# A change to a kernel

A Trainium2 kernel in raw Bass. Each change is traced through the code before it is run; then its result is given, and at the end why.

## The inputs

From the reference program:

~~~python
kernel_name = 'mk_perceiver_d1_seqx_r4_7192e1'
~~~

The reference program's inputs, by name, type and shape:

~~~text
x: float32 [8, 64, 256]
ctx_1024: float32 [8, 1601, 256]
L0_xattn_Wq: float32 [256, 256]
L0_xattn_bq: float32 [256]
L0_xattn_Wk: float32 [256, 256]
L0_xattn_bk: float32 [256]
L0_xattn_Wv: float32 [256, 256]
L0_xattn_bv: float32 [256]
L0_xattn_Wo: float32 [256, 256]
L0_xattn_bo: float32 [256]
L0_attn_Wq: float32 [256, 256]
L0_attn_bq: float32 [256]
L0_attn_Wk: float32 [256, 256]
L0_attn_bk: float32 [256]
L0_attn_Wv: float32 [256, 256]
L0_attn_bv: float32 [256]
L0_ffn_centroids: float32 [8, 256]
L0_ffn_routing_bias: float32 [8]
L0_ffn_Wfc_r: float32 [8, 1024, 256]
L0_ffn_Wproj_r: float32 [8, 256, 1024]
L0_ffn_Wfc_sh: float32 [2, 1024, 256]
L0_ffn_Wproj_sh: float32 [2, 256, 1024]
~~~

## The kernel

This version passes the check below. Parts that the changes do not touch are left out, as marked.

~~~python
from contextlib import ExitStack
import concourse.bass as bass
from concourse import mybir
ALU = mybir.AluOpType
ACT = mybir.ActivationFunctionType
AX_X = mybir.AxisListType.X
F32 = mybir.dt.float32
F32R = mybir.dt.float32r
U32 = mybir.dt.uint32
P = 128
D = 256
C = D // P
B, SQ, KV = 8, 64, 1601
T = B // 2
N = B * SQ
F = 1024
J = F // P
SHARED, ROUTED, TOP = 2, 8, 2
KT = -(-KV // P)
KREM = KV - (KT - 1) * P
BANK = 512
SCH = -(-KV // BANK)
TG = -(-KT // 4)
STEP_W = C * P + D
EPS = 1e-5
SCALE = 1.0 / 16.0
# ... lines 27 to 32 stand in the diff
UNITS = 2 * SHARED * J
XWQT, XWKT, XWVT, XWO, AWQ, AWK, AWVT = range(7)
XBQ, XBK, XBV, ABQ, ABK, CENT = range(6)
NCOLS = CENT + ROUTED
EARLY_W = (5, 0, 0)
def scols(ch):
    return slice(ch * BANK, min(KV, (ch + 1) * BANK))
def plan():
    order = []
    for t in range(T - 1):
        c = t - 1
        chain = (lambda *names: [(name, c) for name in names]) if c >= 0 else (lambda *names: [])
# ... lines 45 to 53 left out
    order += [("T", t, 0), ("T", t, 1), ("xn3T", c - 1), ("T", t, 2), ("mixT", c), ("T", t, 3), ("proj", c),
              ("norm2", c), ("split", 0), ("W", t, 0, 3), ("split", 1), ("W", t, 3, 5), ("split", 2), ("xn2T", c),
              ("W", t, 5, 7), ("split", 3), ("tq", c), ("W", t, 7, 9), ("sc", c), ("exp2", c), ("split", 4),
              ("W", t, 9, 10), ("v", c), ("lead", 0), ("split", 5), ("W", t, 10, 11), ("lead", 1),
              ("W", t, 11, KT), ("split", 6), ("probT", c), ("lead", 2), ("split", 7), ("unit", 0),
              ("mixT", t), ("z", c), ("unit", 1),
              ("proj", t), ("norm3", c),
              ("unit", 2), ("norm2", t), ("split", 8), ("unit", 3), ("xn3T", c), ("xn2T", t),
              ("split", 9), ("unit", 4), ("tq", t), ("split", 10), ("unit", 5), ("sc", t), ("split", 11), ("unit", 6),
              ("exp2", t), ("v", t), ("unit", 7), ("split", 12), ("split", 13), ("probT", t), ("route", 0),
              ("unit", 8), ("split", 14), ("z", t), ("route", 1), ("unit", 9), ("norm3", t), ("split", 15),
              ("route", 2), ("unit", 10), ("xn3T", t), ("unit", 11), ("route", 3), ("sigmoid", ),
              ("top2", ), ("indices", ),
# ... lines 67 to 75 stand in the diff
        def sb(name, shape, dt=F32, stack=whole):
            return stack.enter_context(nc.sbuf_tensor(name, shape, dt))
        def sem(name):
            return whole.enter_context(nc.semaphore(name))
        ident = sb("ident", [P, P])
        mask = sb("mask", [P, P])
        neghalf = sb("neghalf", [P, T])
        tri = sb("tri", [P, P])
        ones = sb("ones", [P, P])
        iota8 = sb("iota8", [P, T, ROUTED])
        iota128 = sb("iota128", [P, ROUTED])
        over_no = sb("over_no", [P, OVER, ROUTED])
        zeros = sb("zeros", [P, D])
# ... lines 89 to 91 left out
        xs = sb("xs", [P, T, D])
        xn = sb("xn", [P, T, D])
        xT = sb("xT", [P, C, N])
        xh = sb("xh", [P, C, N], F32R)
        xl = sb("xl", [P, C, N], F32R)
# ... lines 97 to 114 left out
        idxf = sb("idxf", [P, T, TOP])
        hot = sb("hot", [P, TOP, T, ROUTED])
        gat = sb("gat", [P, TOP, T, ROUTED])
        chosen = sb("chosen", [P, T, ROUTED])
        before = sb("before", [P, T, ROUTED])
# ... lines 120 to 124 left out
        after = sb("after", [P, OVER, ROUTED])
        expert_f = sb("expert_f", [P, SLOTS])
        expert_of = sb("expert_of", [P, SLOTS], U32)
        base = sb("base", [P, 2, ROUTED])
        row = sb("row", [P, T, ROUTED])
        first = sb("first", [P, T, ROUTED])
        rows_of_f = sb("rows_of_f", [P, TOP, T])
        rows_of = sb("rows_of", [P, TOP, T], U32)
        g2 = sb("g2", [P, TOP, T])
        gap = sb("gap", [P, T])
        hraw = sb("hraw", [P, LEAD, HALF])
        hhi = sb("hhi", [P, LEAD, HALF], F32R)
        hlo = sb("hlo", [P, LEAD, HALF], F32R)
        notes = sb("notes", [P, TOP, T, 2])
# ... lines 139 to 144 stand in the diff
            for i in range(2):
                ctx[i] = sb(f"ctx{i}", [P, 2, KT, D], F32, phase1)
                ctxT[i] = sb(f"ctxT{i}", [P, 2, C, KV], F32, phase1)
            squares = sb("squares", [P, 7, C, D + 1], F32, phase1)
            aq = sb("aq", [P, C, D], F32, phase1)
            wvo = sb("wvo", [P, C, D], F32, phase1)
            a2 = sb("a2", [P, C, D], F32, phase1)
            bcast = sb("bcast", [P, 3, C, P], F32, phase1)
            wrow = sb("wrow", [P, 2, D + 1], F32, phase1)
            product = sb("product", [P, D], F32, phase1)
            qT = sb("qT", [P, C, N], F32, phase1)
# ... lines 156 to 166 left out
        with ExitStack() as shared_phase:
            raw[0] = sb("raw0", [P, J, STEP_W], F32, shared_phase)
            whi[0] = sb("whi0", [P, J, STEP_W], F32R, shared_phase)
            wlo[0] = sb("wlo0", [P, J, STEP_W], F32R, shared_phase)
            raw[1] = sb("raw1", [P, J, STEP_W], F32, shared_phase)
            whi[1] = sb("whi1", [P, J, STEP_W], F32R, shared_phase)
            wlo[1] = sb("wlo1", [P, J, STEP_W], F32R, shared_phase)
        ring, dhi, dlo = [None] * RING, [None, None], [None, None]
        ring[0] = sb("ring0", [P, J, STEP_W])
        dhi[1] = sb("dhi1", [P, J, D], F32R)
        dlo[1] = sb("dlo1", [P, J, D], F32R)
        xrow = sb("xrow", [P, RING, D])
        slot_h = sb("slot_h", [P, 2, BANK])
        slot_hhi = sb("slot_hhi", [P, 2, BANK], F32R)
        slot_hlo = sb("slot_hlo", [P, 2, BANK], F32R)
        ring[1] = sb("ring1", [P, J, STEP_W])
        picked = sb("picked", [P, TOP, T, D])
        y_rows = sb("y_rows", [P, SLOTS, D])
        sb("rest_of_wlo1", [P, (2 * J * STEP_W - TOP * N // P * D) // D - SLOTS, D])
        ring[2] = sb("ring2", [P, J, STEP_W])
        ring[3] = sb("ring3", [P, J, STEP_W])
# ... lines 188 to 193 stand in the diff
        PT = 4
        PO = 6
        CHAIN = 7
        def chain_bank(t):
            return CHAIN if t < T - 1 else PT + 1
        x_in, query_squares_in, squares_in, cols_in, rows_in = (
            sem("x_in"), sem("query_squares_in"), sem("squares_in"), sem("cols_in"), sem("rows_in"))
        ctx_in = [sem("ctx0_in"), sem("ctx1_in")]
        ctxT_in = [[sem("ctxT0_start_in"), sem("ctxT0_rest_in")], [sem("ctxT1_start_in"), sem("ctxT1_rest_in")]]
        raw_in = [sem("raw0_in"), sem("raw1_in")]
        ring_in = [sem(f"ring{b}_in") for b in range(RING)]
        xrow_in, notes_in = [sem(f"xrow{b}_in") for b in range(RING)], sem("notes_in")
        consts = sem("consts")
        pool_own, dve_own = sem("pool_own"), sem("dve_own")
        bcast_ready = sem("bcast_ready")
        fold_ps, fold_act, fold_dve = sem("fold_ps"), sem("fold_act"), sem("fold_dve")
        var_ready, rstd_ready = sem("var_ready"), sem("rstd_ready")
        xn1_ready, xT_ps, xT_sb, q_ps, q_sb = (
            sem("xn1_ready"), sem("xT_ps"), sem("xT_sb"), sem("q_ps"), sem("q_sb"))
        scores_ps, nb_ready, exp_done = sem("scores_ps"), sem("nb_ready"), sem("exp_done")
        probT_ps, probT_act, probT_dve = sem("probT_ps"), sem("probT_act"), sem("probT_dve")
        pv_ps, mix_ready, mixT_ps, mixT_sb = sem("pv_ps"), sem("mix_ready"), sem("mixT_ps"), sem("mixT_sb")
        proj_ps, x1_ready, xn2_ready, xn2T_ps, xn2T_sb = (
            sem("proj_ps"), sem("x1_ready"), sem("xn2_ready"), sem("xn2T_ps"), sem("xn2T_sb"))
        tq_ps, tq_sb, c2_sb = sem("tq_ps"), sem("tq_sb"), sem("c2_sb")
        sc2_ps, sm_ready, nb2_ready, prob2_ready = (
            sem("sc2_ps"), sem("sm_ready"), sem("nb2_ready"), sem("prob2_ready"))
        v_ps, v_sb, prob2T_ps, prob2T_sb = sem("v_ps"), sem("v_sb"), sem("prob2T_ps"), sem("prob2T_sb")
        z_ps, x2_ready, xn3_ready, xn3T_ps, xn3T_sb = (
            sem("z_ps"), sem("x2_ready"), sem("xn3_ready"), sem("xn3T_ps"), sem("xn3T_sb"))
        xh_ready, xl_ready = sem("xh_ready"), sem("xl_ready")
        route_ps, rz_ready, sig_ready, gap_ready, tanh_done = (
            sem("route_ps"), sem("rz_ready"), sem("sig_ready"), sem("gap_ready"), sem("tanh_done"))
        chosen_ready, rank_ps, expert_ready, rows_of_ready = (
            sem("chosen_ready"), sem("rank_ps"), sem("expert_ready"), sem("rows_of_ready"))
        slots_zeroed, notes_blank, scattered, notes_ready, noted = (
            sem("slots_zeroed"), sem("notes_blank"), sem("scattered"), sem("notes_ready"), sem("noted"))
# ... lines 231 to 237 stand in the diff
            sem("slot_down_ps"), sem("result_row_ready"), sem("y_rows_ready"), sem("y_rows_out"))
        slot_hhi_ready, slot_hlo_ready, dhi_ready, dlo_ready = (
            sem("slot_hhi_ready"), sem("slot_hlo_ready"), sem("dhi_ready"), sem("dlo_ready"))
        picked_in = [sem(f"picked{t}_in") for t in range(T)]
        y_ready, y_out = sem("y_ready"), sem("y_out")
        H_BANKS = (0, 1, 4)
        SHARED_BANK = 2
        SLOT_OUT_BANKS, SLOT_X_BANK = (4, 6), 5
        ROUTE_BANK, RANK_BANK = 6, 7
        ORDER = plan()
        NORMS = {item: 2 + n for n, item in enumerate(item for item in ORDER if item[0] in ("proj", "z"))}
        def unit_at(n):
            return (n // J) % SHARED, n % J, n // (SHARED * J)
        block = whole.enter_context(nc.Block())
        @block.sync
        def _(sp):
            sp.dma_start(squares[:, 0:2], squares_d[:, 0:2]).then_inc(query_squares_in, 16)
            sp.dma_start(xs[:, :, :], x_d.rearrange("(t p) d -> p t d", p=P)).then_inc(x_in, 16)
            sp.dma_start(cols[:, :, :], cols_d.rearrange("(c p) n -> p c n", p=P)).then_inc(cols_in, 16)
            def load_ctxT(t):
                if t >= 2:
                    sp.wait_ge(scores_ps, SCH * (t - 1))
                for half, s in enumerate((slice(0, 2 * BANK), slice(2 * BANK, KV))):
                    sp.dma_start(ctxT[t % 2][:, :, :, s],
                                 ctxT_d[2 * t:2 * t + 2, :, s].rearrange("b (c p) k -> p b c k", p=P)
                                 ).then_inc(ctxT_in[t % 2][half], 16)
            def load_ctx(t):
                if t >= 2:
                    sp.wait_ge(pv_ps, t - 1)
                for b in range(2):
                    sp.dma_start(ctx[t % 2][:, b, 0:KT - 1, :],
                                 ctx_d[2 * t + b, 0:(KT - 1) * P].rearrange("(k p) d -> p k d", p=P)
                                 ).then_inc(ctx_in[t % 2], 16)
                    sp.dma_start(ctx[t % 2][0:KREM, b, KT - 1, :],
                                 ctx_d[2 * t + b, (KT - 1) * P:KV]).then_inc(ctx_in[t % 2], 16)
            load_ctxT(0)
            sp.dma_start(squares[:, 2:7], squares_d[:, 2:7]).then_inc(squares_in, 16)
            sp.dma_start(rows[:, :], rows_d.partition_broadcast(P)).then_inc(rows_in, 16)
            load_ctx(0)
            load_ctxT(1)
            for t in range(1, T - 1):
                load_ctxT(t + 1)
                load_ctx(t)
            load_ctx(T - 1)
            sp.dma_start(raw[0][:, :, :], experts_d[0]).then_inc(raw_in[0], 16)
            sp.wait_ge(pv_ps, T - 1)
            sp.wait_ge(scores_ps, SCH * (T - 1))
            sp.dma_start(raw[1][:, :, :], experts_d[1]).then_inc(raw_in[1], 16)
            sp.wait_ge(consts, 7)
# ... lines 287 to 292 stand in the diff
            sp.wait_ge(pv_ps, T)
            load(2, 2)
            load(3, 3)
            sp.wait_ge(wlo_ready, J)
            load(0, 0)
            sp.wait_ge(wlo_ready, 2 * J)
            load(1, 1)
            slots_x = slot_x_d.rearrange("(s p) d -> p s d", p=P)
            def load_rows(b, slot):
                sp.dma_start(xrow[:, b, :], slots_x[:, bass.ds(slot, 1), :].rearrange("p s d -> p (s d)")
                             ).then_inc(xrow_in[b], 16)
            sp.wait_ge(scattered, 16 * TOP * T)
            sp.wait_ge(down_ps, UNITS - J)
            for b in range(RING):
                load_rows(b, b)
            sp.wait_ge(noted, 16 * TOP * T)
            sp.dma_start(slot_notes[:, :, :], notes_d.rearrange("(s p) n -> p s n", p=P)).then_inc(notes_in, 16)
            sp.wait_ge(expert_ready, 1)
            def feed(b, slot):
                expert = sp.value_load(expert_of[0:1, bass.ds(slot, 1)], min_val=0, max_val=ROUTED - 1)
                sp.wait_ge(xrowT_ps, slot - RING + 1)
                load_rows(b, slot)
                sp.wait_ge(slot_hidden_ps, 2 * (slot - RING) + 2)
                sp.wait_ge(dlo_ready, 2 * (slot - RING) + 2)
                load(b, expert)
            with sp.Fori(1, SLOTS // RING) as turn:
                for b in range(RING):
# ... lines 320 to 326 stand in the diff
            for t in range(T):
                sp.wait_ge(y_ready, t + 1)
                sp.dma_start(out_d[t * P:(t + 1) * P, :], xs[:, t, :]).then_inc(y_out, 16)
            sp.wait_ge(y_out, 16 * T)
        @block.gpsimd
        def _(pool):
            own = [0]
            def link(ins):
                own[0] += 1
                ins.then_inc(pool_own, 1)
                pool.wait_ge(pool_own, own[0])
            pool.memset(neghalf[:, :], -0.5).then_inc(consts, 1)
            link(pool.memset(ident[:, :], 0.0))
            pool.affine_select(out=ident[:, :], in_=ident[:, :], compare_op=ALU.not_equal, fill=1.0, base=0,
                               pattern=[[-1, P]], channel_multiplier=1).then_inc(consts, 1)
            pool.memset(ones[:, :], 1.0).then_inc(consts, 1)
            link(pool.memset(mask[:, :], 0.0))
            link(pool.affine_select(out=mask[:, :], in_=mask[:, :], compare_op=ALU.is_ge, fill=MASKED, base=0,
                                    pattern=[[-1, P]], channel_multiplier=1))
# ... lines 346 to 348 left out
            pool.affine_select(out=tri[:, :], in_=tri[:, :], compare_op=ALU.is_ge, fill=0.0, base=-1,
                               pattern=[[1, P]], channel_multiplier=-1).then_inc(consts, 1)
            pool.memset(zeros[:, :], 0.0).then_inc(consts, 1)
            pool.wait_ge(consts, 6)
            link(pool.iota(iota128[:, :], pattern=[[P, ROUTED]], base=0, channel_multiplier=0,
                           allow_small_or_imprecise_dtypes=True))
            link(pool.iota(over_no[:, :, :], pattern=[[1, OVER], [0, ROUTED]], base=0, channel_multiplier=0,
                           allow_small_or_imprecise_dtypes=True))
            link(pool.iota(expert_f[:, :], pattern=[[1, SLOTS]], base=0, channel_multiplier=0,
                           allow_small_or_imprecise_dtypes=True))
            link(pool.memset(blank_notes[:, :, :], 0.0))
            link(pool.iota(blank_notes[:, :, 0], pattern=[[P, SLOTS]], base=TOP * N, channel_multiplier=1,
                           allow_small_or_imprecise_dtypes=True))
            for k in range(TOP):
                link(pool.iota(notes[:, k, :, 0], pattern=[[P, T]], base=k * N, channel_multiplier=1,
                               allow_small_or_imprecise_dtypes=True))
            link(pool.memset(before[:, 0, :], 0.0))
            link(pool.memset(ones8[:, :], 1.0))
            pool.iota(iota8[:, :, :], pattern=[[0, T], [1, ROUTED]], base=0, channel_multiplier=0,
                      allow_small_or_imprecise_dtypes=True).then_inc(consts, 1)
            pool.wait_ge(consts, 7)
            pool.wait_ge(var_ready, 1)
            pool.tensor_tensor(rstd[:, :], veps[:, :], neghalf[:, :], ALU.pow).then_inc(rstd_ready, 1)
            for what, *args in ORDER:
                if what in ("proj", "z"):
                    t, = args
# ... lines 375 to 380 stand in the diff
                for t in range(T):
                    pool.indirect_dma_start(out=slot_x_d,
                                            out_offset=bass.IndirectOffsetOnAxis(ap=rows_of[:, k, t:t + 1], axis=0),
                                            in_=xn[:, t, :], in_offset=None).then_inc(scattered, 16)
            pool.wait_ge(notes_blank, 16)
            pool.wait_ge(notes_ready, 1)
            for k in range(TOP):
                for t in range(T):
                    pool.indirect_dma_start(out=notes_d,
                                            out_offset=bass.IndirectOffsetOnAxis(ap=rows_of[:, k, t:t + 1], axis=0),
                                            in_=notes[:, k, t, :], in_offset=None).then_inc(noted, 16)
# ... lines 392 to 402 stand in the diff
                return pe.matmul(out, lhsT, rhs, start=first, stop=last)
            def fold(b, left, right):
                for m in range(C):
                    for k in range(C):
                        ins = mm(bank(b, m * D, D), squares[:, left, k, m * P:(m + 1) * P],
                                 squares[:, right, k, 0:D], k == 0, k == C - 1)
                ins.then_inc(fold_ps, 1)
            def fold_vec(b, at, left, col):
                for m in range(C):
                    for k in range(C):
                        ins = mm(bank(b, at + m, 1), squares[:, left, k, m * P:(m + 1) * P],
# ... lines 414 to 459 left out
            def transpose_probs(t, g):
# ... lines 461 to 474 left out
                ins.then_inc(probT_ps, 1)
# ... lines 476 to 578 left out
                for c in range(C):
                    for p, (wp, xp) in enumerate(parts):
                        ins = mm(h, wp[w][:, j, c * P:(c + 1) * P], xp[:, c, tok],
                                 c == 0 and p == 0, c == C - 1 and p == len(parts) - 1)
                ins.then_inc(hidden_ps, 1)
            def unit_down(n):
                e, j, half = unit_at(n)
                for p, (hp, wp) in enumerate(((hhi, whi), (hhi, wlo), (hlo, whi))):
                    if hp is hhi:
                        pe.wait_ge(hhi_ready, n + 1)
                    else:
# ... lines 590 to 599 stand in the diff
                    pe.wait_ge(gelu_done, n - LEAD + 1)
                e, j, half = unit_at(n)
                pe.wait_ge(xl_ready, 2 * (half + 1))
                pe.wait_ge(wlo_ready, J * e + j + 1)
                hidden(n, slice(half * HALF, (half + 1) * HALF))
            def unit(n):
                unit_down(n)
                if n + LEAD < UNITS:
                    unit_hidden(n + LEAD)
            def slot_rows(b, n):
                pe.wait_ge(xrow_in[b], 16 * n)
# ... lines 611 to 613 left out
            mine = {"T": transpose_probs, "S": scores, "W": weigh, "mixT": chain_mixT, "proj": chain_proj,
                    "xn2T": chain_xn2T, "tq": chain_tq, "sc": chain_scores, "v": chain_v,
                    "probT": chain_prob2T, "z": chain_z, "xn3T": chain_xn3T, "lead": unit_hidden,
                    "unit": unit, "route": route, "rank": ranks, "slot_rows": lambda: slot_rows(0, 1)}
# ... lines 618 to 620 left out
            def slot_hidden(b, half):
                for j in range(4 * half, 4 * half + 4):
                    for c in range(C):
                        ins = mm(bank(H_BANKS[half], (j % 4) * P, P), ring[b][:, j, c * P:(c + 1) * P],
# ... lines 625 to 628 left out
                pe.wait_ge(xrowT_sb, slot + 1)
                slot_hidden(b, 0)
            def slot_down(slot, b, half):
                if half == 0:
                    pe.wait_ge(y_rows_ready, slot + 1)
                pe.wait_ge(slot_hlo_ready, 2 * slot + half + 1)
                pe.wait_ge(dlo_ready, 2 * slot + half + 1)
                for j in range(4 * half, 4 * half + 4):
                    h = slice((j % 4) * P, (j % 4 + 1) * P)
                    for p, (hp, wp) in enumerate(((slot_hhi, dhi), (slot_hhi, dlo), (slot_hlo, dhi))):
                        ins = mm(bank(SLOT_OUT_BANKS[b % 2], 0, D), hp[:, half, h], wp[b % 2][:, j, :],
# ... lines 640 to 645 stand in the diff
                if not last:
                    slot_rows(after, n_after)
# ... lines 648 to 653 stand in the diff
            with pe.Fori(0, SLOTS // RING) as turn:
                for b in range(RING):
                    slot_step(turn * RING + b, b, turn + 1)
# ... lines 657 to 662 stand in the diff
            act.activation(aq[:, :, :].rearrange("p c d -> p (c d)"), bank(0), ACT.Copy, scale=SCALE
                           ).then_inc(fold_act, 1)
            for h in range(2):
                act.wait_ge(xT_ps, h + 1)
                act.activation(xT[:, :, 2 * h * P:2 * (h + 1) * P].rearrange("p c (t n) -> p t c n", t=2),
                               bank(PT + h).rearrange("p (t c n) -> p t c n", t=2, c=C), ACT.Copy
                               ).then_inc(xT_sb, 1)
            act.wait_ge(fold_dve, 1)
            for h in range(2):
                act.wait_ge(q_ps, h + 1)
                for c in range(C):
# ... lines 674 to 682 left out
            def probT_copy(t, g):
                if g == 1:
                    return
                act.wait_ge(probT_ps, TG * t + g + 1)
                if g == TG - 1:
# ... lines 688 to 717 left out
            def split(q):
                e, j = q // J, q % J
# ... lines 720 to 723 left out
                if q == J:
                    act.wait_ge(pv_ps, T)
                split_high(j, e % 2)
            def stage(n):
# ... lines 728 to 732 left out
                if n >= LEAD:
                    act.wait_ge(down_ps, n - LEAD + 1)
                act.activation(hhi[:, n % LEAD, :], hraw[:, n % LEAD, :], ACT.Copy).then_inc(hhi_ready, 1)
            def unit(n):
# ... lines 737 to 743 left out
            def gates():
                act.wait_ge(gap_ready, 1)
                act.activation(gap[:, :], gap[:, :], ACT.Tanh, scale=0.5).then_inc(tanh_done, 1)
            def split_down(b, half):
                steps = slice(4 * half, 4 * half + 4)
                act.activation(dhi[b % 2][:, steps, :], ring[b][:, steps, C * P:STEP_W], ACT.Copy
                               ).then_inc(dhi_ready, 1)
            def first_split_down(half):
                act.wait_ge(ring_in[0], 16)
                split_down(0, half)
# ... lines 754 to 760 left out
            mine = {"T": probT_copy, "exp": exps, "xn2T": xn2T_copy, "tq": tq_copy, "exp2": exp2,
                    "probT": prob2T_copy, "xn3T": xn3T_copy, "split": split, "unit": unit,
                    "lead": stage, "sigmoid": route, "gates": gates,
# ... lines 764 to 767 left out
            def slot_features(slot, half):
                act.wait_ge(slot_hidden_ps, 2 * slot + half + 1)
                act.activation(slot_h[:, half, :], bank(H_BANKS[half]), ACT.Gelu).then_inc(slot_gelu, 1)
                act.wait_ge(slot_gelu, 2 * slot + half + 1)
                act.activation(slot_hhi[:, half, :], slot_h[:, half, :], ACT.Copy).then_inc(slot_hhi_ready, 1)
            def slot_step(slot, b, n, last=False):
                slot_features(slot, 1)
                if not last:
# ... lines 776 to 781 left out
            with act.Fori(0, SLOTS // RING) as turn:
                for b in range(RING):
                    slot_step(turn * RING + b, b, turn + 1)
            for b in range(SLOTS % RING):
                slot = SLOTS - SLOTS % RING + b
                slot_step(slot, b, SLOTS // RING + 1, last=slot == SLOTS - 1)
        @block.vector
        def _(dve):
            own = [0]
            def link(ins):
                own[0] += 1
                ins.then_inc(dve_own, 1)
                dve.wait_ge(dve_own, own[0])
            def stats_of(t):
                link(dve.bn_stats(stats[:, t, :], xs[:, t, :]))
                link(dve.bn_aggr(mv[:, t, :], stats[:, t, :]))
                dve.tensor_scalar(veps[:, t:t + 1], mv[:, t, 1:2], EPS, None, ALU.add).then_inc(var_ready, 1)
            def norm(t, ready):
                dve.wait_ge(rstd_ready, ready)
                return dve.tensor_scalar(xn[:, t, :], xs[:, t, :], mv[:, t, 0:1], rstd[:, t:t + 1],
                                         ALU.subtract, ALU.mult)
            def q_dot_bk(out, t, attention):
                return dve.tensor_tensor_reduce(product[:, :], xn[:, t, :], wrow[:, attention, 0:D], 1.0,
                                                wrow[:, attention, D:D + 1], ALU.mult, ALU.add, out)
            dve.wait_ge(x_in, 16)
            for t in range(T):
                ins = dve.bn_stats(stats[:, t, :], xs[:, t, :])
# ... lines 809 to 812 left out
            dve.tensor_scalar(veps[:, :], mv[:, :, 1], EPS, None, ALU.add).then_inc(var_ready, 1)
            dve.wait_ge(consts, 7)
            dve.wait_ge(cols_in, 16)
            for n, col in enumerate((XBK, XBV, ABK)):
                for c in range(C):
                    ins = dve.tensor_scalar(bcast[:, n, c, :], ones[:, :], cols[:, c, col:col + 1], None, ALU.mult)
                ins.then_inc(bcast_ready, 1)
            dve.wait_ge(rstd_ready, 1)
            for t in range(T):
                dve.tensor_scalar(xn[:, t, :], xs[:, t, :], mv[:, t, 0:1], rstd[:, t:t + 1],
                                  ALU.subtract, ALU.mult).then_inc(xn1_ready, 1)
            dve.wait_ge(fold_ps, 2)
            dve.tensor_scalar(wrow[:, 0, :], bank(1, 0, D + 1), SCALE, None, ALU.mult)
            dve.tensor_scalar(vecs[:, 0:C], bank(1, D + 1, C), SCALE, None, ALU.mult).then_inc(fold_dve, 1)
# ... lines 827 to 829 left out
            def max_chunk(t, ch):
                dve.wait_ge(scores_ps, SCH * t + ch + 1)
                ins = dve.tensor_reduce(cmax[:, ch:ch + 1], psum[:, scols(ch)], AX_X, ALU.max)
                if ch == SCH - 1:
                    link(ins)
                    link(dve.tensor_reduce(small[:, 0:1], cmax[:, :], AX_X, ALU.max))
                    link(dve.tensor_tensor(small[:, 1:2], small[:, 0:1], cq[:, t:t + 1], ALU.add))
                    if t >= 1:
                        dve.wait_ge(exp_done, SCH * t)
                    dve.tensor_tensor(nb[:, :], cq[:, t:t + 1], small[:, 1:2], ALU.subtract).then_inc(nb_ready, 1)
# ... lines 840 to 843 left out
            dve.tensor_tensor(mix[:, :], bank(PO, 0, D), rows[:, 0:D], ALU.add).then_inc(fold_dve, 1)
            dve.tensor_scalar(vecs[:, C:2 * C], bank(PO, D, C), SCALE, None, ALU.mult).then_inc(fold_dve, 1)
            dve.tensor_scalar(wrow[:, 1, :], bank(CHAIN, 0, D + 1), SCALE, None, ALU.mult).then_inc(fold_dve, 1)
            def x_bias():
                dve.wait_ge(fold_dve, 2)
                for t in range(T):
                    ins = dve.tensor_tensor(xs[:, t, :], xs[:, t, :], mix[:, :], ALU.add)
                link(ins)
            def probT_copy(t, g):
                if g == 1:
                    dve.wait_ge(probT_ps, TG * t + g + 1)
                    dve.tensor_copy(probT[:, 4 * g:4 * g + 4, :].rearrange("p k n -> p (k n)"),
                                    bank(PT + g % 2)).then_inc(probT_dve, 1)
            def mix_scale(t):
                dve.wait_ge(exp_done, SCH * (t + 1))
                link(dve.tensor_reduce(small[:, 2:3], lsum[:, t % 2, :], AX_X, ALU.add))
                link(dve.reciprocal(linv[:, 0:1], small[:, 2:3]))
                dve.wait_ge(pv_ps, t + 1)
                dve.tensor_scalar(mix[:, :], bank(PO, 0, D), linv[:, 0:1], None, ALU.mult).then_inc(mix_ready, 1)
# ... lines 863 to 866 left out
            def x1_add(t):
                dve.wait_ge(proj_ps, t + 1)
                dve.tensor_tensor(xs[:, t, :], bank(chain_bank(t), 0, D), xs[:, t, :], ALU.add).then_inc(x1_ready, 1)
# ... lines 870 to 875 left out
            def softmax2(t):
                dve.wait_ge(sc2_ps, t + 1)
                dve.wait_ge(c2_sb, t + 1)
                dve.tensor_tensor(sm[:, :], bank(chain_bank(t), 0, P), mask[:, :], ALU.add).then_inc(sm_ready, 1)
                dve.wait_ge(sm_ready, t + 1)
                link(dve.tensor_reduce(small2[:, 0:1], sm[:, :], AX_X, ALU.max))
                link(dve.tensor_tensor(small2[:, 1:2], small2[:, 0:1], c2[:, :], ALU.add))
                dve.tensor_tensor(nb2[:, :], c2[:, :], small2[:, 1:2], ALU.subtract).then_inc(nb2_ready, 1)
            def v_copy(t):
                dve.wait_ge(v_ps, t + 1)
                dve.tensor_tensor(v2[:, :], bank(chain_bank(t), 0, D), rows[:, D:2 * D], ALU.add).then_inc(v_sb, 1)
            def x2_add(t):
# ... lines 888 to 890 left out
                dve.scalar_tensor_tensor(xs[:, t, :], bank(chain_bank(t), 0, D), linv[:, 1:2], xs[:, t, :],
                                         ALU.mult, ALU.add).then_inc(x2_ready, 1)
                dve.wait_ge(x2_ready, t + 1)
                stats_of(t)
            def norm3(t):
                norm(t, NORMS["z", t]).then_inc(xn3_ready, 1)
                dve.wait_ge(xn3_ready, t + 1)
                link(dve.tensor_tensor(xs[:, t, :], xs[:, t, :], xn[:, t, :], ALU.add))
            def split_x(t):
                tok = slice(t * P, (t + 1) * P)
                dve.wait_ge(xh_ready, t + 1)
                dve.tensor_tensor(xl[:, :, tok], xT[:, :, tok], xh[:, :, tok].bitcast(F32), ALU.subtract
# ... lines 903 to 910 left out
            def split_low(q, j, w):
                dve.wait_ge(whi_ready, q + 1)
                dve.tensor_tensor(wlo[w][:, j, :], raw[w][:, j, :], whi[w][:, j, :].bitcast(F32), ALU.subtract
                                  ).then_inc(wlo_ready, 1)
            def stage(n):
                dve.wait_ge(hhi_ready, n + 1)
                dve.tensor_tensor(hlo[:, n % LEAD, :], hraw[:, n % LEAD, :], hhi[:, n % LEAD, :].bitcast(F32),
                                  ALU.subtract).then_inc(hlo_ready, 1)
            def unit(n):
                if n + LEAD < UNITS:
                    stage(n + LEAD)
            def route():
# ... lines 923 to 925 left out
                dve.tensor_tensor(rz[:, 1, :, :], z,
                                  rows[:, 2 * D:2 * D + ROUTED].unsqueeze(1).to_broadcast([P, T, ROUTED]),
                                  ALU.add).then_inc(rz_ready, 1)
            def top2():
                dve.wait_ge(sig_ready, 1)
                sgf = sg[:, :, :, :].rearrange("p a t e -> p (a t e)")
                link(dve.tensor_scalar(sgf, sgf, 1.0, None, ALU.add))
# ... lines 933 to 940 left out
            def mark():
                link(dve.tensor_copy(idxf[:, :, :], idx8[:, :, 0:TOP]))
                for k in range(TOP):
                    ins = dve.tensor_tensor(hot[:, k, :, :], iota8[:, :, :],
                                            idxf[:, :, k:k + 1].to_broadcast([P, T, ROUTED]), ALU.is_equal)
                link(ins)
            def choices():
                link(dve.tensor_tensor(chosen[:, :, :], hot[:, 0, :, :], hot[:, 1, :, :], ALU.add))
                for t in range(1, T):
                    link(dve.tensor_tensor(before[:, t, :], before[:, t - 1, :], chosen[:, t - 1, :], ALU.add))
                dve.tensor_tensor(total[:, :], before[:, T - 1, :], chosen[:, T - 1, :], ALU.add
                                  ).then_inc(chosen_ready, 1)
            def place():
# ... lines 954 to 956 left out
                link(dve.tensor_scalar(over[:, 0, :], count[:, :], P + 0.5, None, ALU.is_gt))
                for most in (2 * P, 3 * P):
                    link(dve.scalar_tensor_tensor(over[:, 0, :], count[:, :], most + 0.5, over[:, 0, :],
                                                  ALU.is_gt, ALU.add))
            def place_experts():
                link(dve.tensor_tensor_scan(over[:, 1, :], ones8[:, :], over[:, 0, :], 0.0, ALU.mult, ALU.add))
                link(dve.tensor_tensor(over[:, 2, :], over[:, 1, :], over[:, 0, :], ALU.subtract))
                link(dve.tensor_scalar(base[:, 0, :], over[:, 2, :], ROUTED - 1.0, float(P), ALU.add, ALU.mult))
                link(dve.tensor_tensor(base[:, 1, :], iota128[:, :], base[:, 0, :], ALU.subtract))
            def place_rows():
                link(dve.tensor_scalar(first[:, :, :], rank[:, :, :], P - 0.5, None, ALU.is_lt))
                link(dve.tensor_tensor(first[:, :, :], first[:, :, :],
                                       base[:, 1, :].unsqueeze(1).to_broadcast([P, T, ROUTED]), ALU.mult))
                link(dve.tensor_tensor(row[:, :, :], rank[:, :, :],
                                       base[:, 0, :].unsqueeze(1).to_broadcast([P, T, ROUTED]), ALU.add))
                link(dve.tensor_tensor(row[:, :, :], row[:, :, :], first[:, :, :], ALU.add))
            def place_tokens():
                for k in range(TOP):
                    ins = dve.tensor_tensor(gat[:, k, :, :], hot[:, k, :, :], row[:, :, :], ALU.mult)
                link(ins)
                link(dve.tensor_reduce(rows_of_f[:, :, :], gat[:, :, :, :], AX_X, ALU.add))
                dve.tensor_copy(rows_of[:, :, :], rows_of_f[:, :, :]).then_inc(rows_of_ready, 1)
            def tables():
                link(dve.tensor_tensor(after[:, :, :], over[:, 1, :].unsqueeze(1).to_broadcast([P, OVER, ROUTED]),
                                       over_no[:, :, :], ALU.is_le))
                link(dve.tensor_reduce(expert_f[:, ROUTED:SLOTS], after[:, :, :], AX_X, ALU.add))
                link(dve.tensor_scalar(expert_f[:, ROUTED:SLOTS], expert_f[:, ROUTED:SLOTS], ROUTED - 1.0, None,
                                       ALU.min))
                dve.tensor_copy(expert_of[:, :], expert_f[:, :]).then_inc(expert_ready, 1)
            def gap_of():
                dve.wait_ge(rows_of_ready, 1)
                for k in range(TOP):
                    ins = dve.tensor_tensor(gat[:, k, :, :], hot[:, k, :, :], sg[:, 0, :, :], ALU.mult)
                link(ins)
                link(dve.tensor_reduce(g2[:, :, :], gat[:, :, :, :], AX_X, ALU.add))
                dve.tensor_tensor(gap[:, :], g2[:, 0, :], g2[:, 1, :], ALU.subtract).then_inc(gap_ready, 1)
            def gates():
                dve.wait_ge(tanh_done, 1)
# ... lines 995 to 1004 stand in the diff
                                ).then_inc(xrowT_sb, 1)
            def split_down(slot, b, half):
                steps = slice(4 * half, 4 * half + 4)
                dve.wait_ge(dhi_ready, 2 * slot + half + 1)
                dve.tensor_tensor(dlo[b % 2][:, steps, :], ring[b][:, steps, C * P:STEP_W],
                                  dhi[b % 2][:, steps, :].bitcast(F32), ALU.subtract).then_inc(dlo_ready, 1)
            mine = {"T": probT_copy, "x_bias": x_bias, "S": max_chunk, "W": weigh, "mixT": mixT_copy, "proj": x1_stats,
                    "norm2": norm2, "norm3": norm3,
                    "tq": c2_dot, "sc": softmax2, "v": v_copy, "z": x2_add, "xn3T": split_x,
                    "split": lambda q: split_low(q, q % J, q // J % 2),
# ... lines 1015 to 1021 stand in the diff
                    mine[what](*args)
            def low_features(slot, half):
# ... lines 1024 to 1032 stand in the diff
                    low_features(slot + 1, 0)
                dve.wait_ge(slot_down_ps, slot + 1)
                dve.wait_ge(notes_in, 16)
                dve.tensor_scalar(y_rows[:, bass.ds(slot, 1), :].rearrange("p s d -> p (s d)"),
                                  bank(SLOT_OUT_BANKS[b % 2], 0, D),
                                  slot_notes[:, bass.ds(slot, 1), 1:2].rearrange("p s n -> p (s n)"), None, ALU.mult
                                  ).then_inc(y_rows_ready, 1)
                if not last:
                    split_down(slot + 1, (b + 1) % RING, 1)
            dve.memset(c2[:, :], 0.0).then_inc(y_rows_ready, 2)
            low_features(0, 0)
            with dve.Fori(0, SLOTS // RING) as turn:
                for b in range(RING):
                    slot_step(turn * RING + b, b)
# ... lines 1047 to 1060 stand in the diff
    from concourse import mybir as mb
    from concourse.bass_utils import run_bass_kernel_spmd
    a = {k: np.asarray(v) for k, v in inputs.items()}
    def up(w):
        return w.reshape(-1, J, P, C, P).transpose(0, 4, 1, 3, 2).reshape(-1, P, J, C * P)
    def down(w):
        return w.reshape(-1, D, J, P).transpose(0, 3, 2, 1)
    squares = np.stack([a["L0_xattn_Wq"].T, a["L0_xattn_Wk"].T, a["L0_xattn_Wv"].T, a["L0_xattn_Wo"],
                        a["L0_attn_Wq"], a["L0_attn_Wk"], a["L0_attn_Wv"].T])
    beside = np.stack([a["L0_xattn_bq"], a["L0_xattn_bk"], a["L0_xattn_bv"], a["L0_xattn_bo"],
                       a["L0_attn_bq"], a["L0_attn_bk"], a["L0_attn_bv"]])
    squares = np.concatenate([squares, beside[:, :, None]], axis=2)
    arrays = {
        "x_in_dram": a["x"].reshape(N, D),
# ... lines 1075 to 1088 left out
    out = nc.dram_tensor("out_dram", (N, D), mb.dt.float32, kind="ExternalOutput").ap()
    slot_x = nc.dram_tensor("slot_x_dram", (SLOTS * P, D), mb.dt.float32, kind="Internal").ap()
    notes = nc.dram_tensor("notes_dram", (SLOTS * P, 2), mb.dt.float32, kind="Internal").ap()
    results = nc.dram_tensor("results_dram", (TOP * N + SLOTS * P, D), mb.dt.float32, kind="Internal").ap()
# ... lines 1093 to 1095 left out
~~~

## The check

Each version is built for the chip and then run in the instruction-level simulator with its race detector on. The run must end, and the outputs must be finite and agree with the reference within bounds. A version can fail by a data race, a semaphore race, a deadlock, NaN or inf, wrong values, a read of memory that it has not written, or a refusal by the build. The simulator fills memory that was never written with NaN and refuses most reads of bytes that still belong to an earlier tile. The race detector takes semaphore waits and drains, with what follows from them, as order. Queue order serves between TensorE's matmuls and transposes, except in the row-tile case below; on another engine it does not order a compute instruction's write after an earlier compute instruction's read, whatever the distance. It also counts as data races, when nothing orders them, two engines on one PSUM bank and 32-partition quadrant, reads included; two matmuls from different row tiles of one tiling mode into one bank and quadrant; and two Pool instructions in which different Q7 cores both read or both write the same 16 partitions, the cores being counted from each operand's start partition. A wait on an engine's compute instruction covers its earlier compute instructions. Most reads of SBUF or PSUM bytes last written under another tensor's name are refused, padding included.

## Change 1, to the kernel above

~~~diff
--- before.py
+++ after.py
@@ -27,6 +27,7 @@
 MASKED = -3.0e38
 OVER = (TOP * N - ROUTED) // P
 SLOTS = ROUTED + OVER
+DIRECT = 2
 RING = 4
 LEAD = 3
 HALF = N // 2
@@ -67,9 +68,9 @@
               ("unit", 12), ("hot", ), ("choices", ), ("unit", 13), ("unit", 14), ("unit", 15), ("rank", ),
               ("place", ), ("place_experts", ), ("unit", 16), ("place_rows", ), ("place_tokens", ),
               ("unit", 17), ("tables", ), ("unit", 18), ("gap", ), ("unit", 19), ("gates", ), ("unit", 20),
-              ("unit", 21), ("unit", 22), ("unit", 23), ("shared_out", 0)]
+              ("unit", 21), ("unit", 22), ("unit", 23)]
     order += [("unit", 24), ("slot_down", 0), ("unit", 25), ("unit", 26), ("slot_down", 1), ("unit", 27),
-              ("unit", 28), ("slot_rows", ), ("unit", 29), ("unit", 30), ("unit", 31), ("shared_out", 1)]
+              ("unit", 28), ("slot_rows", ), ("unit", 29), ("unit", 30), ("unit", 31)]
     return order
 def build(nc, x_d, ctx_d, ctxT_d, squares_d, cols_d, rows_d, experts_d, out_d, slot_x_d, notes_d, results_d):
     with ExitStack() as whole:
@@ -139,6 +140,7 @@
         blank_notes = sb("blank_notes", [P, SLOTS, 2])
         slot_notes = sb("slot_notes", [P, SLOTS, 2])
         result_row = sb("result_row", [P, SLOTS], U32)
+        token_of = sb("token_of", [P, 2, DIRECT])
         with ExitStack() as phase1:
             sb("room_for_expert0", [P, J, STEP_W], F32, phase1)
             ctx, ctxT = [None, None], [None, None]
@@ -188,6 +190,8 @@
         dhi[0] = sb("dhi0", [P, J, D], F32R)
         dlo[0] = sb("dlo0", [P, J, D], F32R)
         xrowT = sb("xrowT", [P, C, P])
+        token_no = sb("token_no", [P, N])
+        places = sb("places", [P, DIRECT, N])
         psum = whole.enter_context(nc.psum_tensor("psum", [P, 8 * BANK], F32))
         def bank(b, lo=0, n=BANK):
             return psum[:, b * BANK + lo:b * BANK + lo + n]
@@ -231,7 +235,9 @@
         whi_ready, wlo_ready = sem("whi_ready"), sem("wlo_ready")
         hidden_ps, gelu_done, hhi_ready, hlo_ready = (
             sem("hidden_ps"), sem("gelu_done"), sem("hhi_ready"), sem("hlo_ready"))
-        down_ps, shared_read = sem("down_ps"), sem("shared_read")
+        down_ps = sem("down_ps")
+        results_zeroed, places_ready, combined_ps = sem("results_zeroed"), sem("places_ready"), sem("combined_ps")
+        picked_summed = sem("picked_summed")
         xrowT_ps, xrowT_sb, slot_hidden_ps, slot_gelu = (
             sem("xrowT_ps"), sem("xrowT_sb"), sem("slot_hidden_ps"), sem("slot_gelu"))
         slot_down_ps, result_row_ready, y_rows_ready, y_rows_out = (
@@ -287,6 +293,8 @@
             sp.dma_start(slot_x_d.rearrange("(s p) d -> p s d", p=P),
                          zeros[:, :].unsqueeze(1).to_broadcast([P, SLOTS, D])).then_inc(slots_zeroed, 16)
             sp.dma_start(notes_d.rearrange("(s p) n -> p s n", p=P), blank_notes[:, :, :]).then_inc(notes_blank, 16)
+            sp.dma_start(results_d[0:TOP * N].rearrange("(s p) d -> p s d", p=P),
+                         zeros[:, :].unsqueeze(1).to_broadcast([P, TOP * T, D])).then_inc(results_zeroed, 16)
             def load(b, expert):
                 sp.dma_start(ring[b][:, :, :], experts_d[bass.ds(expert + SHARED, 1)].rearrange("e p j w -> p (e j) w")
                              ).then_inc(ring_in[b], 16)
@@ -320,7 +328,7 @@
                     feed(b, turn * RING + b)
             for b in range(SLOTS % RING):
                 feed(b, SLOTS - SLOTS % RING + b)
-            sp.wait_ge(y_rows_out, 16 * SLOTS)
+            sp.wait_ge(y_rows_out, 16 * (SLOTS - DIRECT))
             results = results_d[0:TOP * N].rearrange("(k t p) d -> p k t d", k=TOP, p=P)
             for t in range(T):
                 sp.dma_start(picked[:, :, t, :], results[:, :, t, :]).then_inc(picked_in[t], 16)
@@ -375,6 +383,9 @@
                     pool.wait_ge(var_ready, NORMS[what, t])
                     pool.tensor_tensor(rstd[:, t:t + 1], veps[:, t:t + 1], neghalf[:, t:t + 1], ALU.pow
                                        ).then_inc(rstd_ready, 1)
+            pool.wait_ge(probT_ps, TG * T)
+            link(pool.iota(token_no[:, :], pattern=[[1, N]], base=0, channel_multiplier=0,
+                           allow_small_or_imprecise_dtypes=True))
             pool.wait_ge(slots_zeroed, 16)
             pool.wait_ge(rows_of_ready, 1)
             for k in range(TOP):
@@ -392,11 +403,25 @@
             pool.wait_ge(notes_in, 16)
             pool.tensor_copy(result_row[:, :], slot_notes[:, :, 0]).then_inc(result_row_ready, 1)
             pool.wait_ge(result_row_ready, 1)
-            for slot in range(SLOTS):
+            ids = slot_notes[:, SLOTS - DIRECT:SLOTS, 0]
+            link(pool.tensor_scalar(token_of[:, 0, :], ids, N - 0.5, float(N), ALU.is_gt, ALU.mult))
+            link(pool.tensor_tensor(token_of[:, 1, :], ids, token_of[:, 0, :], ALU.subtract))
+            for n in range(DIRECT):
+                pool.tensor_scalar(places[:, n, :], token_no[:, :], token_of[:, 1, n:n + 1], None, ALU.is_equal
+                                   ).then_inc(places_ready, 1)
+            pool.wait_ge(results_zeroed, 16)
+            for slot in range(SLOTS - DIRECT):
                 pool.wait_ge(y_rows_ready, slot + 3)
                 pool.indirect_dma_start(out=results_d,
                                         out_offset=bass.IndirectOffsetOnAxis(ap=result_row[:, slot:slot + 1], axis=0),
                                         in_=y_rows[:, slot, :], in_offset=None).then_inc(y_rows_out, 16)
+            for t in range(2, T):
+                pool.wait_ge(picked_in[t], 16)
+                for k in range(TOP):
+                    ins = pool.tensor_tensor(xs[:, t, :], xs[:, t, :], picked[:, k, t, :], ALU.add)
+                    if k < TOP - 1:
+                        link(ins)
+                ins.then_inc(picked_summed, 1)
         @block.tensor
         def _(pe):
             def mm(out, lhsT, rhs, first, last):
@@ -590,10 +615,9 @@
                         pe.wait_ge(hlo_ready, n + 1)
                     for tile in range(2):
                         first = (e, j, p, tile) == (0, 0, 0, 0)
-                        last = (e, j, p) == (SHARED - 1, J - 1, 2)
                         ins = pe.matmul(bank(SHARED_BANK + half, tile * D, D),
                                         hp[:, n % LEAD, tile * P:(tile + 1) * P], wp[e][:, j, C * P:STEP_W],
-                                        start=first, stop=last, skip_group_check=True)
+                                        start=first, stop=False, skip_group_check=True)
                 ins.then_inc(down_ps, 1)
             def unit_hidden(n):
                 if n >= LEAD:
@@ -640,6 +664,14 @@
                                  (j, p) == (0, 0), (j, p) == (J - 1, 2))
                 if half == 1:
                     ins.then_inc(slot_down_ps, 1)
+            def combine(n):
+                slot = SLOTS - DIRECT + n
+                pe.wait_ge(places_ready, n + 1)
+                pe.wait_ge(y_rows_ready, slot + 3)
+                for t in range(T):
+                    pe.matmul(bank(SHARED_BANK + t // 2, (t % 2) * D, D), places[:, n, t * P:(t + 1) * P],
+                              y_rows[:, slot, :], start=False, stop=n == DIRECT - 1, skip_group_check=True
+                              ).then_inc(combined_ps, 1)
             def slot_step(slot, b, n, last=False):
                 slot_hidden(b, 1)
                 after, n_after = (b + 1) % RING, n + (b + 1) // RING
@@ -648,6 +680,8 @@
                 slot_down(slot, b, 0)
                 if not last:
                     slot_start(slot + 1, after, n_after)
+                else:
+                    combine(0)
                 slot_down(slot, b, 1)
             pe.wait_ge(gelu_done, UNITS)
             slot_start(0, 0, 1)
@@ -657,6 +691,7 @@
             for b in range(SLOTS % RING):
                 slot = SLOTS - SLOTS % RING + b
                 slot_step(slot, b, SLOTS // RING + 1, last=slot == SLOTS - 1)
+            combine(DIRECT - 1)
         @block.scalar
         def _(act):
             act.wait_ge(fold_ps, 1)
@@ -995,10 +1030,6 @@
                 for k in range(TOP):
                     ins = dve.tensor_scalar(notes[:, k, :, 1], gap[:, :], 0.5 - k, 0.5, ALU.mult, ALU.add)
                 ins.then_inc(notes_ready, 1)
-            def shared_out(half):
-                dve.wait_ge(down_ps, SHARED * J * (half + 1))
-                flat = xs[:, 2 * half:2 * half + 2, :].rearrange("p t d -> p (t d)")
-                dve.tensor_tensor(flat, bank(SHARED_BANK + half), flat, ALU.add).then_inc(shared_read, 1)
             def rows_copy(n):
                 dve.wait_ge(xrowT_ps, n)
                 dve.tensor_copy(xrowT[:, :, :].rearrange("p c n -> p (c n)"), bank(SLOT_X_BANK, 0, D)
@@ -1015,7 +1046,7 @@
                     "unit": unit, "lead": stage, "sigmoid": route, "top2": top2,
                     "indices": indices, "hot": mark, "choices": choices, "place": place,
                     "place_experts": place_experts, "place_rows": place_rows, "place_tokens": place_tokens,
-                    "tables": tables, "gap": gap_of, "gates": gates, "shared_out": shared_out,
+                    "tables": tables, "gap": gap_of, "gates": gates,
                     "slot_rows": lambda: rows_copy(1), "slot_down": lambda half: split_down(0, 0, half)}
             for what, *args in ORDER:
                 if what in mine:
@@ -1024,9 +1055,16 @@
                 dve.wait_ge(slot_hhi_ready, 2 * slot + half + 1)
                 dve.tensor_tensor(slot_hlo[:, half, :], slot_h[:, half, :], slot_hhi[:, half, :].bitcast(F32),
                                   ALU.subtract).then_inc(slot_hlo_ready, 1)
+            def add_picked(t):
+                dve.wait_ge(picked_in[t], 16)
+                for k in range(TOP):
+                    link(dve.tensor_tensor(xs[:, t, :], xs[:, t, :], picked[:, k, t, :], ALU.add))
             def slot_step(slot, b, last=False):
                 if not last:
                     rows_copy(slot + 2)
+                else:
+                    for t in range(2):
+                        add_picked(t)
                 low_features(slot, 1)
                 if not last:
                     split_down(slot + 1, (b + 1) % RING, 0)
@@ -1047,14 +1085,12 @@
             for b in range(SLOTS % RING):
                 slot = SLOTS - SLOTS % RING + b
                 slot_step(slot, b, last=slot == SLOTS - 1)
-            dve.wait_ge(shared_read, 2)
             for t in range(T):
-                dve.wait_ge(picked_in[t], 16)
-                for k in range(TOP):
-                    ins = dve.tensor_tensor(xs[:, t, :], xs[:, t, :], picked[:, k, t, :], ALU.add)
-                    if k < TOP - 1:
-                        link(ins)
-                ins.then_inc(y_ready, 1)
+                dve.wait_ge(combined_ps, T * (DIRECT - 1) + 2 * (t // 2 + 1))
+                if t >= 2:
+                    dve.wait_ge(picked_summed, t - 1)
+                dve.tensor_tensor(xs[:, t, :], bank(SHARED_BANK + t // 2, (t % 2) * D, D), xs[:, t, :], ALU.add
+                                  ).then_inc(y_ready, 1)
 def kernel(**inputs):
     import numpy as np
     import concourse.bacc as bacc
~~~

### Trace

1. Hunks, in order.
- Constant `DIRECT = 2`. With N = 512, `OVER` = 1016 // 128 = 7 and `SLOTS` = 15.
- `plan()` loses both `shared_out` items.
- New `token_of` [P,2,2], `token_no` [P,512] and `places` [P,2,512].
- `shared_read` goes; `results_zeroed`, `places_ready`, `combined_ps` and `picked_summed` come.
- SP zeroes 1024 rows of `results_d`, and waits for 13 scatters instead of 15.
- Pool writes `token_no`, `token_of` and `places`, scatters 13 slots, and adds `picked` for t = 2, 3.
- PE drops `last` from `unit_down` and gains `combine` on banks 2 and 3.
- DVE loses `shared_out`, gains `add_picked` for t = 0, 1, and gets a new final loop.

2. Does the token arithmetic hold? A row id is `k * N + token`, so 0..1023, or a blank from 1024 upward. `ids, N - 0.5, float(N), ALU.is_gt, ALU.mult` gives 0 or 512. Id 5 stays 5 and id 517 becomes 5. Blank id 1024+13·128 = 2688 becomes 2176, which matches no entry of `token_no` 0..511. The values are exact in fp32. Both intermediates go through `link`, and `token_no` was linked earlier. The operands are SBUF, with one fp32 pointer scalar, and nothing touches PSUM.

3. Matmul shapes: `places[:, n, t*P:(t+1)*P]` is 128 slot rows by 128 tokens, and `y_rows[:, slot, :]` is 128 by 256. The product is `lhsT.T @ rhs`, tokens by D, into bank 2 + t//2 at column (t%2)·256, the layout `unit_down` uses for half and tile. The gate is already in `y_rows`, through `slot_notes` column 1. A blank row has gate 0 and a zero row in `places`.

4. Does `start=False` add to the shared sum? In `unit_down`, `first` is true once per half, at tile 0. It clears the whole bank's bits. Tile 1's first matmul then overwrites and sets its bits, and the rest accumulate. The Trainium skill's PSUM page says a matmul without `first_mm` accumulates where the bit is set. Between the units and `combine`, the slot phase uses banks 0 and 1 (`H_BANKS[half]`), 4 and 6 (outputs) and 5 (rows). Banks 2 and 3 keep sums and bits. The group now stays open until `stop=n == DIRECT - 1`; the skill says `last_mm` has no effect on hardware, and the check is skipped by `skip_group_check=True`.

5. Semaphore counts for `y_rows_ready`: the `memset` gives 2 and slot s brings it to s+3. `combine(0)`, slot 13, waits for 16; `combine(1)`, slot 14, for 17. Pool's last scatter, slot 12, waits for 15. The counts match.

6. Can the tail deadlock? The dynamic loop covers slots 0..11, and 12, 13, 14 are static. In DVE's step 14, `add_picked(0)` waits for SP's load, which needs 13 scatters. These need `y_rows_ready` 15, `places` finished and `results_zeroed`, all from earlier work. SP must first finish `feed` for slot 14: `xrowT_ps` 11, `slot_hidden_ps` 22, `dlo_ready` 22, reached long before. PE in step 14 runs `slot_down(14, b, 0)` on `slot_hlo_ready` 29 and `dlo_ready` 29, supplied within DVE's step 13. Then `combine(0)` needs 16, also from step 13. `slot_down(.., 1)` needs `slot_hlo_ready` 30, which comes after `add_picked`. DVE then waits for `slot_down_ps` 15. No cycle appears.

7. Final reads: `combined_ps` gains 4 per combine. DVE waits for 4+2 = 6 at t = 0, 1, when both tiles of bank 2 are complete in both combines. At t = 2, 3 it waits for 8. PE may still write bank 3 while DVE reads bank 2; those are different banks. One engine makes the increments, so no value is ambiguous.

8. `xs` writers: DVE adds to tiles 0 and 1 through `link`; Pool adds to tiles 2 and 3. Pool's prior waits on `y_rows_ready` cover DVE's earlier `norm3` writes. Its two k additions are separated by `link`. DVE reads tile 2 after `picked_summed` 1 and tile 3 after 2. SP stores tile t only after `y_ready`. With `shared_out` gone, its `down_ps` waits go too; `combined_ps` covers the earlier matmuls of the same PE queue.

9. DRAM: the zero DMA writes [P, 8, 256], 1024 rows, from `zeros`, after `consts` 7. Pool waits `results_zeroed` 16 before any scatter. SP reads after `y_rows_out` 208, the full total, so the rows omitted by slots 13 and 14 read as zero. Each direct contribution is counted once, in PSUM.

10. Memory reuse, in fp32 words from the start of phase 1. The six shared buffers take 24576, and the reused names inside fill them exactly (2048+3840+2304 = 8192 for the last pair). ring2 and ring3 reach 32768, dhi0 and dlo0 36864, xrowT 37120, `token_no` 37632, `places` 38656. In phase 1: room 4096, contexts 26120, squares 3598, three of 512, bcast 768, wrow 514, product 256 put `qT` at about 36888..37912. So `token_no` lies on `qT`, and `places` on its tail and on unprinted tensors.

11. Is the `token_no` write ordered after those uses? Pool first walks `ORDER`, waiting for `var_ready` through the last `z`, then `probT_ps` 16. PE issues the transposes of a t after its scores, so the last `qT` reads are covered. `places` comes after `notes_in`, behind `noted` and `notes_ready`, hence after DVE `gates`, ACT's `tanh_done` and PE's ranks. The unprinted names are phase 1 tensors, used before those points as far as the printed order shows. Both new buffers are fully written before they are read.

12. Does growth matter for space? `token_of` adds 16 bytes throughout. The other two end near 38656 words while phase 1 has further tensors after 37912; the total cannot be formed from the printed lines.

13. Weighing: the riskiest new access is `combine` accumulating onto banks 2 and 3 after the slot phase. The bits left by `unit_down`, with the `y_rows_ready` and `combined_ps` counts, close it. The reuse under `places` is next, closed by `notes_in`. No fault was found, so the forecast is a pass, with a remainder for the unprinted phase 1 lines.

Verdict before the run: it passes the check (chance of passing: 87 in 100).

### Result

The version passed the check. It also gave the right result on a Trainium2 chip.

## Why change 1 passed

A near version failed with a data race:

~~~text
PsumBankConflict: PSUM bank conflict (core 0): DVE READ(psum) and the earlier PE WRITE(psum) both use PSUM bank 2, partitions 0-31, and nothing orders them: the earlier instruction is PE instruction #1373 and engine DVE is only synchronized with PE instructions through #1372.
Prior Instruction I-1979 :  PE Matmult out=[dt.float32@psum_set+1280:[[4096, 128], [1, 256]]] in=[dt.float32@y_rows_set+3584:[[3840, 128], [1, 256]], dt.float32@places_set+640:[[1024, 128], [1, 128]]] start_tensor_calc=False stop_tensor_calc=True tile_size=(128, 128) tile_position=(0, 0)  update:S[combined_ps]++1
[cut]
~~~

From that version to this one:

~~~diff
--- before.py
+++ after.py
@@ -1087,5 +1087,5 @@
                 slot_step(slot, b, last=slot == SLOTS - 1)
             for t in range(T):
-                dve.wait_ge(combined_ps, T * (DIRECT - 1) + t + 1)
+                dve.wait_ge(combined_ps, T * (DIRECT - 1) + 2 * (t // 2 + 1))
                 if t >= 2:
                     dve.wait_ge(picked_summed, t - 1)
~~~

The easiest place to break is the final DVE loop. It reads banks 2 and 3 while PE may still be finishing `combine(DIRECT - 1)`. Tiles 0 and 1 share bank 2, and tiles 2 and 3 share bank 3. DVE must therefore wait for both matmuls of a bank, not only for the tile that it reads. `dve.wait_ge(combined_ps, T * (DIRECT - 1) + 2 * (t // 2 + 1))` asks for 6 at t = 0, 1 and for 8 at t = 2, 3.

The near version waited for `T * (DIRECT - 1) + t + 1`, which is 5 at t = 0. That covers PE instruction #1372, but not #1373. The message gives #1373's output as `psum_set+1280`, which is bank 2, column 256. Its operands are `places_set+640` (n = 1, t = 1) and `y_rows_set+3584` (slot 14). The columns are disjoint, yet the bank and quadrant are the same. The near line would leave the same gap at t = 2, with 7 against 8 (not run).

The deciding rule is in the check, the message and the Trainium skill's PSUM page: order engines by bank and quadrant, not by address. The sums stay intact because banks 2 and 3 keep their set bits, so `start=False` adds to them.

The trace in hindsight. The forecast was right. Step 7 decided it: waits of 6 and 8 let DVE read only a bank that PE has finished, and the near version's message confirms that this count matters. The recount agrees: 15 slots, a last `y_rows_ready` of 17, a `y_rows_out` total of 208, and `token_no` from word 37120, inside `qT` at about 36888..37912. Steps 10 to 12 rested partly on left-out lines: the later phase 1 tensors and the uses of `qT`. The result settles those doubts about space and reuse for the checked run, and the accumulation of step 4 gave the right result on the chip. Step 13 named the accumulation as the riskiest access and counted the `combined_ps` waits among what closes it.

To carry over. When several matmul outputs are packed into one PSUM bank and quadrant and another engine reads them in parts, check that each read waits for the last matmul into that bank and quadrant that is not itself held behind the read, not just for the matmul that wrote its columns.
